# A change to a kernel

A Trainium2 kernel in raw Bass. Each change is traced through the code before it is run; then its result is given, and at the end why.

## The inputs

From the reference program:

~~~python
kernel_name = 'mk_decoder_preln_d1_seqx_r8_6490e1'
~~~

The reference program's inputs, by name, type and shape:

~~~text
x: float32 [16, 128, 256]
ctx_512: float32 [16, 128, 64]
L0_attn_Wr: float32 [256, 256]
L0_attn_br: float32 [256]
L0_attn_Wk: float32 [256, 256]
L0_attn_bk: float32 [256]
L0_attn_Wv: float32 [256, 256]
L0_attn_bv: float32 [256]
L0_attn_Wg: float32 [256, 256]
L0_attn_bg: float32 [256]
L0_attn_Wo: float32 [256, 256]
L0_attn_bo: float32 [256]
L0_attn_ln_g: float32 [256]
L0_attn_ln_b: float32 [256]
L0_attn_maa_k: float32 [256]
L0_attn_maa_v: float32 [256]
L0_attn_maa_r: float32 [256]
L0_attn_maa_g: float32 [256]
L0_attn_time_decay: float32 [32]
L0_attn_time_faaaa: float32 [32]
L0_xattn_Wq: float32 [256, 256]
L0_xattn_Wkv_expand: float32 [512, 64]
L0_xattn_Wout: float32 [256, 256]
L0_ffn_router_w: float32 [8, 256]
L0_ffn_w_gate: float32 [8, 256, 176]
L0_ffn_w_up: float32 [8, 256, 176]
L0_ffn_w_down: float32 [8, 176, 256]
L0_ffn_sw_gate: float32 [256, 704]
L0_ffn_sw_up: float32 [256, 704]
L0_ffn_sw_down: float32 [704, 256]
L0_ffn_shared_gate_w: float32 [256]
~~~

## The kernel

This version passes the check below. Parts that the changes do not touch are left out, as marked.

~~~python
from contextlib import ExitStack
import concourse.bass as bass
from concourse import mybir
F32 = mybir.dt.float32
F32R = mybir.dt.float32r
BF16 = mybir.dt.bfloat16
I32 = mybir.dt.int32
ALU = mybir.AluOpType
ACT = mybir.ActivationFunctionType
AX = mybir.AxisListType.X
P = 128
NEG = -1.0e30
def decoder_layer(nc, x, ctx_in, Wr, br, Wk, bk, Wv, bv, Wg, bg, Wo, bo, ln_g, ln_b,
                  maa_k, maa_v, maa_r, maa_g, time_decay, time_faaaa, Wq, Wkv, Wout,
                  router_w, w_gate, w_up, w_down, sw_gate, sw_up, sw_down, shared_gate_w, out):
    B, T, C = x.shape
    H = time_decay.shape[0]
    N = C // H
    L = ctx_in.shape[2]
    XH = 16
    XD = C // XH
    E, _, I = w_gate.shape
    SI = sw_gate.shape[1]
    KC = C // P
    GB = 4
    NG = B // GB
    GT = GB * T
    NR = E * I
    NF = NR + SI
    FB = -(-NF // P)
    FP = FB * P
    LN_EPS = 1e-5
    GN_EPS = 1e-5 * 64
    assert T == P and KC == 2 and GT == 512 and N == 8 and XD == 16 and NF - (FB - 1) * P == 64
    es = ExitStack()
    with es:
        def sb(name, shape, dt):
            return es.enter_context(nc.sbuf_tensor(name, shape, dt))
        def sem(name):
            return es.enter_context(nc.semaphore(name))
# ... lines 41 to 63 left out
        cols = sb("cols", [P, 9, KC], F32)
        BR, BK, BG, LNG, LNB, MR, MK, MV, MG = range(9)
        mhalf = sb("mhalf", [P, GB], F32)
        rev = sb("rev", [P, E], F32)
        AF = sb("AF", [P, 6216], F32)
        AR = sb("AR", [P, 5120], F32R)
# ... lines 70 to 75 left out
        headmean = sb("headmean", [P, P], F32)
        yc = sb("yc", [P, GT], F32)
# ... lines 78 to 87 left out
        def small(n, w):
            taken[0] += n * w
            return AF[:, taken[0] - n * w:taken[0]].rearrange("p (n w) -> p n w", n=n)
# ... lines 91 to 93 left out
        r_z, r_e, r_d, r_w = (small(GB, 2) for _ in range(4))
        cw, cr, cr2 = (small(GB, E + 1) for _ in range(3))
        def tokens(a):
            return AF[:, a:a + GB * C].rearrange("p (b c) -> p b c", b=GB)
        X = tokens(0)
        XX = AF[:, 0:1024].rearrange("p (k b t) -> p k b t", k=KC, b=GB)
        tok = tokens(1024)
        R0 = 2048
        xnT = AF[:, R0:R0 + KC * GB * (T + 1)].rearrange("p (k b t) -> p k b t", k=KC, b=GB)
        xm = AF[:, R0 + 1032:R0 + 2056].rearrange("p (s n) -> p s n", s=2)
        ring = AF[:, R0:R0 + 2048].rearrange("p (s n) -> p s n", s=4)
        gact = AF[:, 4104:5128].rearrange("p (k n) -> p k n", k=KC)
        xv = AF[:, 4104:5192].rearrange("p (b h d) -> p b h d", b=GB, h=XH)
        VW = 4 * N
        vpad = AF[:, 5192:6216].rearrange("p (s n) -> p s n", s=2)
        gn_tmp = ring[:, 3, :]
        def hl(a, n):
            return AR[:, a:a + 2 * n].rearrange("p (s n) -> p s n", s=2)
        mix = [hl(c * 1024, 512) for c in range(3)]
        rkst = [hl(3072 + n * 1024, 512) for n in range(2)]
        stage = [hl(2048 + n * 1024, 512) for n in range(2)]
        xT = AR[:, 0:2048].rearrange("p (s k n) -> p s k n", s=2, k=KC)
        cT = AR[0:L, 4096:5120].rearrange("p (s n) -> p s n", s=2)
        hT = [hl(2048 + s * 1024, 512) for s in range(2)]
        rbd = [AR[:, s * 2560:s * 2560 + 2048].rearrange("p (a j t) -> p a j t", a=4, j=4) for s in range(2)]
        kst4 = [AR[:, s * 2560 + 2048:s * 2560 + 2560].rearrange("p (a t) -> p a t", a=4) for s in range(2)]
        qst = [AR[:, s * 1024:s * 1024 + 512].rearrange("p (a t) -> p a t", a=4) for s in range(4)]
        kst = [AR[:, s * 1024 + 512:s * 1024 + 1024].rearrange("p (a t) -> p a t", a=4) for s in range(4)]
        rD = nc.dram_tensor("r_parts", (H, 4 * N, GT), F32, kind="Internal").ap()
        kD = nc.dram_tensor("k_parts", (H, 4 * N, GT), F32, kind="Internal").ap()
        qD = nc.dram_tensor("q_parts", (XH, 4 * XD, GT), F32, kind="Internal").ap()
        xkD = nc.dram_tensor("xk_parts", (XH, 4 * XD, GT), F32, kind="Internal").ap()
        PS = [es.enter_context(nc.psum_tensor(f"bank{i}", [P, 512], F32)) for i in range(8)]
# ... lines 127 to 163 left out
        rk_out = [sem("rk_out0"), sem("rk_out1")]
        v_ready = sem("v_ready")
        g_ready = sem("g_ready")
        vpad_zero = sem("vpad_zero")
        vpad_ready = sem("vpad_ready")
        rbd_zero = [sem("rbd_zero0"), sem("rbd_zero1")]
        wkv_in = [sem(f"wkv_in{s}") for s in range(2)]
        s_ready = sem("s_ready")
        pt_ready = sem("pt_ready")
        y_part = sem("y_part")
        y_copied = sem("y_copied")
        gn_mean = sem("gn_mean")
        gn_cent = sem("gn_cent")
        gn_sq = sem("gn_sq")
        gn_var = sem("gn_var")
        gn_eps = sem("gn_eps")
        gn_rstd = sem("gn_rstd")
        gn_scaled = sem("gn_scaled")
        y_gated = sem("y_gated")
        y_hi = sem("y_hi")
        y_lo = sem("y_lo")
        wo_ready = sem("wo_ready")
        xbo_ready = sem("xbo_ready")
        x1_ready = sem("x1_ready")
        ctx_turned = sem("ctx_turned")
        cT_hi = sem("cT_hi")
        cT_lo = sem("cT_lo")
        kp_ready = sem("kp_ready")
        vp_ready = sem("vp_ready")
        xv_one = sem("xv_one")
        xv_ready = sem("xv_ready")
        xT_hi = sem("xT_hi")
        xT_lo = sem("xT_lo")
# ... lines 197 to 220 left out
        c3_ready = sem("c3_ready")
        cw_turned = sem("cw_turned")
        cwT_ready = sem("cwT_ready")
        gate_ready = sem("gate_ready")
        up_ready = sem("up_ready")
        cwb_ready = sem("cwb_ready")
        silu_done = sem("silu_done")
        gu_done = sem("gu_done")
        h_done = sem("h_done")
        h_hi = sem("h_hi")
        h_lo = sem("h_lo")
        down_done = sem("down_done")
        x3_ready = sem("x3_ready")
        out_done = sem("out_done")
        PRIMED = 1
        R_EXP = 14
        R_STEPS = 25
        CONSTS = 4 + 4 + 3 + 1 + 3 * 4 + 1 + E + 3
        block = es.enter_context(nc.Block())
        SQ = [(Wr, wAh[:, 0], wAl[:, 0]), (Wk, wAh[:, 1], wAl[:, 1]), (Wv, wAh[:, 2], wAl[:, 2]),
              (Wg, wAh[:, 3], wAl[:, 3]), (Wo, wAh[:, 4], wAl[:, 4]),
              (Wq, wXh[:, 0], wXl[:, 0]), (Wout, wXh[:, 1], wXl[:, 1])]
        NSQ = len(SQ)
        def sq_raw(n):
            return AF[:, 4608 + (n % 2) * 512:5120 + (n % 2) * 512].rearrange("p (o i) -> p o i", o=KC)
        kv_raw = AF[:, 4352:4608].rearrange("p (o l) -> p o l", o=4)
        FW = []
        for hi_t, lo_t, we, ws in ((wGh, wGl, w_gate, sw_gate), (wUh, wUl, w_up, sw_up)):
            for k in range(KC):
                FW.append((hi_t[:, k, 0:NF], lo_t[:, k, 0:NF], NF,
                           [(0, NR, we[:, k * P:(k + 1) * P, :].rearrange("e p i -> p e i"), E),
                            (NR, NF, ws[k * P:(k + 1) * P, :], 0)]))
        wd = w_down.rearrange("e i h -> (e i) h")
        RB = NR // P
        SB = SI // P
# ... lines 256 to 259 left out
        NFW = len(FW)
        DMA_FW = [len(f[3]) for f in FW]
        def fw_raw(n):
            raw = AF[:, (n % 2) * NF:(n % 2) * NF + FW[n][2]]
            return raw.rearrange("p (j c) -> p j c", c=C) if len(FW[n][0].shape) == 3 else raw
        def fw_in(n):
            return 16 * sum(DMA_FW[m] for m in range(n % 2, n + 1, 2))
        tail_raw = AF[0:64, 4608:4608 + C]
        rw_raw = AF[0:E + 2, 5760:5760 + C]
        SMALL = 1 + 9 + 4 + 2
        @block.sync
        def _(sp):
            sp.dma_start(kv_raw, Wkv.rearrange("(o p) l -> p o l", p=P)).then_inc(small_in, 16)
            for n, v in ((BR, br), (BK, bk), (BG, bg), (LNG, ln_g), (LNB, ln_b), (MR, maa_r), (MK, maa_k), (MV, maa_v), (MG, maa_g)):
                with nc.allow_non_contiguous_dma(reason="256 values"):
                    sp.dma_start(cols[:, n, :], v.rearrange("(k p) -> p k", p=P)).then_inc(small_in, 16)
            sp.dma_start(td[:], time_decay.partition_broadcast(P)).then_inc(small_in, 16)
            sp.dma_start(tf[:], time_faaaa.partition_broadcast(P)).then_inc(small_in, 16)
# ... lines 278 to 300 left out
            with sp.Fori(0, NG) as g:
# ... lines 302 to 315 left out
                for u in range(8):
# ... lines 317 to 324 left out
                    for j in range(4):
                        src = bass.AP(rD.tensor, first + j * 32 * GT, [[GT, 32], [P * GT, 4], [1, T]])
                        sp.dma_start(rbd[s][32 * j:32 * j + 32, :, j, :].bitcast(F32), src).then_inc(wkv_in[s], 16)
                sp.wait_ge(y_part, g * 32 + 32)
                sp.dma_start(cx, ctx_in[bass.ds(g * GB, GB)].rearrange("b t c -> t b c")).then_inc(ctx_arrived, 16)
                for n in range(4):
# ... lines 331 to 350 left out
        def _(pool):
            done = [0]
            def made(ins):
                done[0] += 1
                ins.then_inc(consts, 1)
                pool.wait_ge(consts, done[0])
            for t in (ident, identb):
# ... lines 358 to 388 left out
            pool.wait_ge(dk_i, 1)
            pool.tensor_scalar(dist, dist, 0.0, None, ALU.max).then_inc(dk_p, 1)
            pool.wait_ge(dk_a, 1 + H)
            pool.affine_select(out=decay[:], in_=decay[:], compare_op=ALU.is_gt, fill=0.0, base=0,
# ... lines 393 to 399 left out
            for n in range(1, NFW, 2):
                pool.wait_ge(f_hi, n + 1)
                hi, lo, raw = FW[n][0], FW[n][1], fw_raw(n)
                pool.tensor_tensor(lo, raw, hi.bitcast(F32), ALU.subtract).then_inc(f_lo[1], 1)
            with pool.Fori(0, NG) as g:
                def layer_rstd(s):
                    pool.wait_ge(ln_mean, g * 12 + 4 * s + 4)
                    pool.sem_inc(waited_pool, 1)
                    pool.tensor_scalar(ve[:], mv[:, :, 1], LN_EPS, None, ALU.add).then_inc(ln_var, 1)
                    pool.wait_ge(ln_var, g * 3 + s + 1)
                    pool.tensor_tensor(rstd[:], ve[:], mhalf[:], ALU.pow).then_inc(ln_rstd, 1)
                layer_rstd(0)
                pool.wait_ge(x3_ready, g * 2 + PRIMED)
                pool.sem_inc(waited_pool, 1)
                pool.memset(AF[:, 5192:6216], 0.0).then_inc(vpad_zero, 1)
                pool.memset(xnT[:, :, :, 0:1], 0.0).then_inc(edge_zero, 1)
                for c in range(1, 8, 2):
                    pool.wait_ge(mix_hi, g * 8 + c + 1)
                    pool.tensor_tensor(mix[c % 3][:, 1, :], xm[:, c % 2, :], mix[c % 3][:, 0, :].bitcast(F32),
                                       ALU.subtract).then_inc(mix_lo[1], 1)
                pool.wait_ge(xres_in, g * 16 + 16)
                pool.tensor_tensor(X, X, boB[:].unsqueeze(1).to_broadcast([P, GB, C]), ALU.add).then_inc(xbo_ready, 1)
                pool.wait_ge(mix_used, g * 8 + 8)
                for m in range(2):
                    pool.wait_ge(rk_out[m], g * 128 + 128)
                pool.sem_inc(waited_pool, 1)
                pool.memset(AR[:, 2560:4608].bitcast(F32), 0.0).then_inc(rbd_zero[1], 2)
                for q in range(2):
                    pool.wait_ge(gn_eps, g * 2 + q + 1)
                    pool.tensor_tensor(gn_tmp, gn_tmp, mhalf[:, 0:1].to_broadcast([P, GT]), ALU.pow).then_inc(gn_rstd, 1)
                pool.wait_ge(y_lo, g * 2 + 2)
                pool.sem_inc(waited_pool, 1)
                pool.memset(xv[:, :, :, XD:XD + 1], 1.0).then_inc(xv_one, 1)
                pool.memset(c3, 0.0).then_inc(c3_zero, 1)
                layer_rstd(1)
                layer_rstd(2)
                for j in range(FB):
                    pool.wait_ge(h_hi, g * FB + j + 1)
                    pool.tensor_tensor(hT[j % 2][:, 1, :], ring[:, 2 + j % 2, :], hT[j % 2][:, 0, :].bitcast(F32),
                                       ALU.subtract).then_inc(h_lo, 1)
        @block.scalar
        def _(act):
            act.wait_ge(small_in, 16 * SMALL)
            act.activation(td[:], td[:], ACT.Exp).then_inc(dk_a, 1)
            act.wait_ge(dk_v, 2)
# ... lines 445 to 447 left out
            for n in range(NSQ):
                act.wait_ge(w_tp, n + 1)
                act.activation(SQ[n][1], PS[n % 2][:, :].rearrange("p (i o) -> p i o", i=KC), ACT.Copy).then_inc(w_hi, 1)
            act.wait_ge(w_tp, NSQ + 1)
            act.activation(wKh[:], PS[NSQ % 2][0:L, :], ACT.Copy).then_inc(w_hi, 1)
            act.wait_ge(w_tp, NSQ + 2)
            act.activation(wRh[:], PS[(NSQ + 1) % 2][:, 0:KC * (E + 2)].rearrange("p (k e) -> p k e", k=KC), ACT.Copy).then_inc(w_hi, 1)
            for n in range(NFW):
                act.wait_ge(f_in[n % 2], fw_in(n))
                act.activation(FW[n][0], fw_raw(n), ACT.Copy).then_inc(f_hi, 1)
            act.wait_ge(tail_in, 16)
            act.activation(wDh[0:64, FB - 1, :], tail_raw, ACT.Copy).then_inc(f_hi, 1)
            act.sem_inc(out_done, 16 * PRIMED)
            with act.Fori(0, NG) as g:
                act.wait_ge(xn_turned, g * 12 + 4 + PRIMED)
                act.activation(xnT[:, 0, :, 1:T + 1], PS[6][:, :].rearrange("p (b t) -> p b t", b=GB), ACT.Copy).then_inc(xnT_act, 1)
                def mix_part(c):
                    act.wait_ge(xm_ready, g * 8 + c + 1)
                    if c >= 3:
                        act.wait_ge(mix_used, g * 8 + c - 2)
                    act.activation(mix[c % 3][:, 0, :], xm[:, c % 2, :], ACT.Copy).then_inc(mix_hi, 1)
                def rk_part(n):
                    i, m = n // 2, n % 2
                    act.wait_ge(mix_used, g * 8 + 2 * i + 2)
                    if i:
                        act.wait_ge(rk_out[m], g * 128 + 64)
                    act.activation(rkst[m][:, 0, :], PS[2 * i + m][:, :], ACT.Identity,
                                   bias=cols[:, BR + i, m:m + 1]).then_inc(rk_hi, 1)
                for c in range(4):
                    mix_part(c)
# ... lines 478 to 482 left out
                rk_part(3)
                mix_part(6)
                mix_part(7)
                act.wait_ge(mix_used, g * 8 + 8)
                for m in range(2):
                    act.activation(gact[:, m, :], PS[2 + m][:, :], ACT.Silu, bias=cols[:, BG, m:m + 1]).then_inc(g_ready, 1)
                def pad_v(u):
                    half, b = u // 4, u % 4
                    if u == 0:
                        act.wait_ge(v_ready, g * 2 + 2)
                        act.wait_ge(vpad_zero, g + 1)
                    if u >= 2:
                        act.wait_ge(y_part, g * 32 + 4 * (u - 1))
                    act.activation(vpad[:, u % 2, :].rearrange("p (h n) -> p h n", n=VW)[:, :, 0:N],
                                   tok[:, b, half * P:(half + 1) * P].rearrange("p (h n) -> p h n", n=N), ACT.Copy).then_inc(vpad_ready, 1)
                def copy_y(q):
                    act.wait_ge(y_part, g * 32 + 16 * (q + 1))
                    if q:
                        act.wait_ge(y_gated, g * 2 + 1)
                    act.activation(yc[:], PS[4 + q][:, :], ACT.Copy).then_inc(y_copied, 1)
                def square_y(q):
                    act.wait_ge(gn_cent, g * 2 + q + 1)
                    act.activation(gn_tmp, yc[:], ACT.Square).then_inc(gn_sq, 1)
                def gated_hi(q):
                    act.wait_ge(y_gated, g * 2 + q + 1)
                    if q == 0:
                        act.wait_ge(s_ready, g * 32 + 28)
                    act.activation(xT[:, 0, q, :], gact[:, q, :], ACT.Copy).then_inc(y_hi, 1)
                for u in range(6):
                    pad_v(u)
                copy_y(0)
                pad_v(6)
                square_y(0)
                pad_v(7)
                gated_hi(0)
                copy_y(1)
                square_y(1)
                gated_hi(1)
                act.wait_ge(ctx_turned, g + 1)
                act.activation(cT[:, 0, :], PS[2][0:L, :], ACT.Copy).then_inc(cT_hi, 1)
                for m in range(2):
                    act.wait_ge(kp_ready, g * 2 + m + 1)
                    act.activation(stage[m][:, 0, :], PS[3 + m][:, :], ACT.Copy).then_inc(qk_hi, 1)
                act.wait_ge(xn_turned, g * 12 + 8 + PRIMED)
                for k in range(2):
                    act.activation(xT[:, 0, k, :], PS[6 + k][:, :], ACT.Copy).then_inc(xT_hi, 1)
                for m in range(2):
                    act.wait_ge(qp_ready, g * 2 + m + 1)
                    act.wait_ge(qk_out[m], g * 128 + 64)
                    act.activation(stage[m][:, 0, :], PS[m][:, :], ACT.Copy, scale=float(XD) ** -0.5).then_inc(qk_hi, 1)
                def turned_max(u):
                    act.wait_ge(nm_turned, g * 8 + u + 1)
                    act.activation(nmT[:, u % 2, :], PS[6 + u % 2][:, :].bitcast(BF16)[0:16, 0:P], ACT.Copy).then_inc(nmT_ready, 1)
                def exps(u):
                    for qd in (2 * u, 2 * u + 1):
                        act.wait_ge(t_ready, g * 16 + qd + 1)
                        if qd >= 4:
                            act.wait_ge(o_part, g * 16 + qd - 3)
                        act.activation(ring[:, qd % 4, :], PS[2 + qd % 2][:, :], ACT.Exp).then_inc(p_ready, 1)
                turned_max(0)
                for u in range(8):
# ... lines 544 to 547 left out
                for k in range(2):
                    act.activation(xT[:, 0, k, :], PS[6 + k][:, :], ACT.Copy).then_inc(yT_hi, 1)
                act.wait_ge(xn_turned, g * 12 + 12 + PRIMED)
                for k in range(2):
                    act.activation(xT[:, 0, k, :], PS[6 + k][:, :], ACT.Copy).then_inc(xT_hi, 1)
                act.wait_ge(r_step, g * R_STEPS + R_EXP)
                act.activation(r_e[:], r_z[:], ACT.Exp).then_inc(r_exp, 1)
                def silu(j):
                    act.wait_ge(gate_ready, g * FB + j + 1)
                    if j >= 2:
                        act.wait_ge(gu_done, g * FB + j - 1)
                    act.activation(ring[:, j % 2, :], PS[j % 2][:, :], ACT.Silu).then_inc(silu_done, 1)
                silu(0)
                silu(1)
                act.wait_ge(cw_turned, g + 1)
                act.activation(cwT, PS[5][:, :].bitcast(BF16)[0:96, 0:GT], ACT.Copy).then_inc(cwT_ready, 1)
                for j in range(FB):
                    act.wait_ge(h_done, g * FB + j + 1)
                    if j >= 2:
                        act.wait_ge(down_done, g * FB + j - 1)
                    act.activation(hT[j % 2][:, 0, :], ring[:, 2 + j % 2, :], ACT.Copy).then_inc(h_hi, 1)
                    if j + 2 < FB:
                        silu(j + 2)
# ... lines 571 to 573 left out
        def _(pe):
# ... lines 575 to 600 left out
            with pe.Fori(0, NG) as g:
                def three(out_ap, wh, wl, xh, xl, start, stop, skip=False):
                    mm(out_ap, wh, xh, start=start, stop=False, skip_group_check=skip)
                    mm(out_ap, wh, xl, start=False, stop=False, skip_group_check=skip)
                    return mm(out_ap, wl, xh, start=False, stop=stop, skip_group_check=skip)
                def turn_norm(s):
                    for b in range(GB):
                        pe.wait_ge(xn_ready, g * 12 + 4 * s + b + 1)
                        for k in range(KC):
                            last = nc.tensor.transpose(PS[6 + k][:, b * T:(b + 1) * T], tok[:, b, k * P:(k + 1) * P], ident[:])
                        last.then_inc(xn_turned, 1)
                pe.wait_ge(x3_ready, g * 2 + PRIMED)
                turn_norm(0)
                for i in range(4):
# ... lines 615 to 617 left out
                    for k in range(KC):
# ... lines 619 to 630 left out
                        else:
                            for m in range(2):
                                ms = slice(m * P, (m + 1) * P)
                                last = three(PS[base + m][:, :], wAh[:, i, k, ms], wAl[:, i, k, ms], hi, lo, k == 0, k == 1)
                        last.then_inc(mix_used, 1)
                def scores(p):
                    u, i = p // 4, p % 4
                    s = u % 2
                    if p == 0:
                        pe.wait_ge(v_ready, g * 2 + 2)
                        pe.wait_ge(g_ready, g * 2 + 2)
                    if p >= 4:
                        pe.wait_ge(pt_ready, g * 32 + p - 3)
                    if i == 0:
                        pe.wait_ge(wkv_in[s], g * 320 + 80 * (u // 2) + 80)
                    mm(PS[i][:, :], kst4[s][:, i, :], rbd[s][:, i, :, :], start=True, stop=True).then_inc(s_ready, 1)
                def mixed(p):
                    u, i = p // 4, p % 4
                    b, half = u % 4, u // 4
                    if i == 0:
                        pe.wait_ge(vpad_ready, g * 8 + u + 1)
                    pe.wait_ge(pt_ready, g * 32 + p + 1)
                    for j in range(4):
                        a = (4 * i + j) * VW - j * N
                        last = mm(PS[4 + half][32 * i:32 * i + 32, b * T:(b + 1) * T], vpad[:, u % 2, a:a + VW],
                                  ring[:, p % 3, j * T:(j + 1) * T], start=j == 0, stop=j == 3, skip_group_check=True)
                    last.then_inc(y_part, 1)
                def norm_mean(q):
                    pe.wait_ge(y_copied, g * 2 + q + 1)
                    mm(PS[6 + q][:, :], headmean[:], yc[:], start=True, stop=True).then_inc(gn_mean, 1)
                def norm_var(q):
                    pe.wait_ge(gn_sq, g * 2 + q + 1)
                    mm(PS[6 + q][:, :], headmean[:], gn_tmp, start=True, stop=True).then_inc(gn_var, 1)
                for p in range(32):
                    scores(p)
                    if p >= 2:
                        mixed(p - 2)
                    if p == 20:
                        norm_mean(0)
                    if p == 24:
                        norm_var(0)
                mixed(30)
                mixed(31)
                norm_mean(1)
                norm_var(1)
                def out_projection(wh, wl, done, hi_ready, lo_ready):
                    for b in range(GB):
                        t = slice(b * T, (b + 1) * T)
                        o = PS[b // 2][:, (b % 2) * C:(b % 2 + 1) * C]
                        for k in range(KC):
                            if b == 0:
                                pe.wait_ge(hi_ready, g * 2 + k + 1)
                                pe.wait_ge(lo_ready, g * 2 + k + 1)
                            mm(o, xT[:, 0, k, t], wh[:, k, :], start=(k == 0 and b % 2 == 0), stop=False, skip_group_check=True)
                            mm(o, xT[:, 0, k, t], wl[:, k, :], start=False, stop=False, skip_group_check=True)
                            last = mm(o, xT[:, 1, k, t], wh[:, k, :], start=False, stop=k == 1, skip_group_check=True)
                        if b % 2:
                            last.then_inc(done, 1)
                out_projection(wAh[:, 4], wAl[:, 4], wo_ready, y_hi, y_lo)
                pe.wait_ge(ctx_arrived, g * 16 + 16)
# ... lines 691 to 733 left out
                def turn_max(u):
                    pe.wait_ge(nm_step, g * 24 + 3 * u + 3)
                    if u >= 2:
                        pe.wait_ge(nmT_ready, g * 8 + u - 1)
                    nc.tensor.transpose(PS[6 + u % 2][:, :].bitcast(BF16)[0:16, 0:P], nm2[:, u % 2, :], identb[:]).then_inc(nm_turned, 1)
# ... lines 739 to 803 left out
                def gate_up(j):
                    js = slice(j * P, (j + 1) * P)
                    for bank, wh, wl, ready, used in ((PS[j % 2], wGh, wGl, gate_ready, silu_done),
                                                      (PS[2 + j % 2], wUh, wUl, up_ready, gu_done)):
                        if j >= 2:
                            pe.wait_ge(used, g * FB + j - 1)
                        for k in range(KC):
                            last = three(bank[:, :], wh[:, k, js], wl[:, k, js], xT[:, 0, k, :], xT[:, 1, k, :], k == 0, k == 1)
                        last.then_inc(ready, 1)
                def combine(j):
                    if j >= 2:
                        pe.wait_ge(h_done, g * FB + j - 1)
                    else:
                        pe.wait_ge(cwT_ready, g + 1)
                    mm(PS[4 + j % 2][:, :], selC[:, j * P:(j + 1) * P], cwT, start=True, stop=True).then_inc(cwb_ready, 1)
                def down(j):
                    pe.wait_ge(h_hi, g * FB + j + 1)
                    pe.wait_ge(h_lo, g * FB + j + 1)
                    hi, lo = hT[j % 2][:, 0, :], hT[j % 2][:, 1, :]
                    for b in range(GB):
                        t = slice(b * T, (b + 1) * T)
                        o = PS[6 + b // 2][:, (b % 2) * C:(b % 2 + 1) * C]
                        mm(o, hi[:, t], wDh[:, j, :], start=(j == 0 and b % 2 == 0), stop=False, skip_group_check=True)
                        mm(o, hi[:, t], wDl[:, j, :], start=False, stop=False, skip_group_check=True)
                        last = mm(o, lo[:, t], wDh[:, j, :], start=False, stop=j == FB - 1, skip_group_check=True)
                    last.then_inc(down_done, 1)
# ... lines 830 to 844 left out
        def _(dve):
            tt, ts, stt = nc.vector.tensor_tensor, nc.vector.tensor_scalar, nc.vector.scalar_tensor_tensor
            nc.vector.memset(rw_raw, 0.0).then_inc(dk_v, 1)
            dve.wait_ge(dk_a, 1)
            ts(td[:], td[:], 1.0e30, -1.0, ALU.min, ALU.mult).then_inc(dk_v, 1)
            for n in range(NSQ):
                dve.wait_ge(w_hi, n + 1)
                tt(SQ[n][2], PS[n % 2][:, :].rearrange("p (i o) -> p i o", i=KC), SQ[n][1].bitcast(F32), ALU.subtract).then_inc(w_lo, 1)
            dve.wait_ge(w_hi, NSQ + 1)
            tt(wKl[:], PS[NSQ % 2][0:L, :], wKh[:].bitcast(F32), ALU.subtract).then_inc(w_lo, 1)
            dve.wait_ge(w_hi, NSQ + 2)
            tt(wRl[:], PS[(NSQ + 1) % 2][:, 0:KC * (E + 2)].rearrange("p (k e) -> p k e", k=KC), wRh[:].bitcast(F32),
               ALU.subtract).then_inc(w_lo, 1)
            dve.wait_ge(dk_p, 2)
            for h in range(H):
                stt(decay[:, h, :], ident[:], tf[:, h:h + 1], decay[:, h, :], ALU.mult, ALU.add).then_inc(dk_v, 1)
            for n in range(0, NFW, 2):
                dve.wait_ge(f_hi, n + 1)
                tt(FW[n][1], fw_raw(n), FW[n][0].bitcast(F32), ALU.subtract).then_inc(f_lo[0], 1)
            dve.wait_ge(f_hi, NFW + 1)
            tt(wDl[0:64, FB - 1, :], tail_raw, wDh[0:64, FB - 1, :].bitcast(F32), ALU.subtract).then_inc(f_lo[0], 1)
            dve.wait_ge(dk_v, 2 + H)
            dve.wait_ge(consts, CONSTS)
            def pair(bank):
                return bank[:, :].rearrange("p (b c) -> p b c", b=2)
            dve.sem_inc(x3_ready, PRIMED)
            with dve.Fori(0, NG) as g:
                def layer_stats(s, src, lo=0, hi=GB):
                    for b in range(GB):
                        nc.vector.bn_stats(st[:, b, :], src[:, b, :]).then_inc(ln_stats, 1)
                    dve.wait_ge(ln_stats, g * 12 + 4 * s + GB)
                    dve.sem_inc(waited_dve, 1)
                    for b in range(GB):
                        nc.vector.bn_aggr(mv[:, b, :], st[:, b, :]).then_inc(ln_mean, 1)
                def layer_apply(s, src):
                    dve.wait_ge(ln_rstd, g * 3 + s + 1)
                    for b in range(GB):
                        ts(tok[:, b, :], src[:, b, :], mv[:, b, 0:1], rstd[:, b:b + 1], ALU.subtract, ALU.mult).then_inc(xn_ready, 1)
                dve.wait_ge(x_in, g * 16 + 16)
                layer_stats(0, tok)
# ... lines 885 to 889 left out
                dve.wait_ge(xnT_act, g + 1)
                tt(XX[:, 0], xnT[:, 0, :, 0:T], xnT[:, 0, :, 1:T + 1], ALU.subtract).then_inc(xx_ready, 1)
                dve.wait_ge(xnT_dve, g + 1)
                tt(XX[:, 1], xnT[:, 1, :, 0:T], xnT[:, 1, :, 1:T + 1], ALU.subtract).then_inc(xx_ready, 1)
                def mixed_input(c):
                    i, k = c // 2, c % 2
                    if c < 2:
                        dve.wait_ge(xx_ready, g * 2 + c + 1)
                    elif c % 2:
                        dve.wait_ge(mix_lo[1], g * 4 + c // 2)
                    else:
                        dve.wait_ge(mix_lo[0], g * 4 + c // 2)
                    stt(xm[:, c % 2, :].rearrange("p (b t) -> p b t", b=GB), XX[:, k], cols[:, MR + i, k:k + 1],
                        xnT[:, k, :, 1:T + 1], ALU.mult, ALU.add).then_inc(xm_ready, 1)
                def mixed_lo(c):
                    dve.wait_ge(mix_hi, g * 8 + c + 1)
                    tt(mix[c % 3][:, 1, :], xm[:, c % 2, :], mix[c % 3][:, 0, :].bitcast(F32), ALU.subtract).then_inc(mix_lo[0], 1)
                def rk_part(n):
                    i, m = n // 2, n % 2
                    dve.wait_ge(rk_hi, g * 4 + n + 1)
                    stt(rkst[m][:, 1, :], PS[2 * i + m][:, :], cols[:, BR + i, m:m + 1], rkst[m][:, 0, :].bitcast(F32),
                        ALU.add, ALU.subtract).then_inc(rk_lo, 1)
                mixed_input(0)
                mixed_input(1)
# ... lines 914 to 919 left out
                        rk_part(c - 2)
                        rk_part(c - 1)
                dve.wait_ge(mix_used, g * 8 + 6)
                for q in range(2):
                    tt(tok[:, 2 * q:2 * q + 2, :], pair(PS[q]), bvB[:].unsqueeze(1).to_broadcast([P, 2, C]), ALU.add).then_inc(v_ready, 1)
                dve.wait_ge(mix_used, g * 8 + 8)
                dve.sem_inc(waited_dve, 1)
                nc.vector.memset(AR[:, 0:2048].bitcast(F32), 0.0).then_inc(rbd_zero[0], 2)
                def weigh(p):
                    first = 16 * (p // 16) + 4 * (p % 4)
                    dve.wait_ge(s_ready, g * 32 + p + 1)
                    if p >= 3:
                        dve.wait_ge(y_part, g * 32 + p - 2)
                    tt(ring[:, p % 3, :].rearrange("p (j t) -> p j t", j=4), PS[p % 4][:, :].rearrange("p (j t) -> p j t", j=4),
                       decay[:, first:first + 4, :], ALU.mult).then_inc(pt_ready, 1)
                def center(q):
                    dve.wait_ge(gn_mean, g * 2 + q + 1)
                    tt(yc[:], yc[:], PS[6 + q][:, :], ALU.subtract).then_inc(gn_cent, 1)
                def add_eps(q):
                    dve.wait_ge(gn_var, g * 2 + q + 1)
                    ts(gn_tmp, PS[6 + q][:, :], GN_EPS, None, ALU.add).then_inc(gn_eps, 1)
                def scale_y(q):
                    dve.wait_ge(gn_rstd, g * 2 + q + 1)
                    stt(yc[:], yc[:], cols[:, LNG, q:q + 1], gn_tmp, ALU.mult, ALU.mult).then_inc(gn_scaled, 1)
                def gate_y(q):
                    dve.wait_ge(gn_scaled, g * 2 + q + 1)
                    stt(gact[:, q, :], yc[:], cols[:, LNB, q:q + 1], gact[:, q, :], ALU.add, ALU.mult).then_inc(y_gated, 1)
                def gated_lo(q):
                    dve.wait_ge(y_hi, g * 2 + q + 1)
                    tt(xT[:, 1, q, :], gact[:, q, :], xT[:, 0, q, :].bitcast(F32), ALU.subtract).then_inc(y_lo, 1)
                for p in range(32):
                    weigh(p)
                    if p == 21:
                        center(0)
                    if p == 25:
                        add_eps(0)
                    if p == 29:
                        scale_y(0)
                        gate_y(0)
                gated_lo(0)
                center(1)
                add_eps(1)
                scale_y(1)
                gate_y(1)
                gated_lo(1)
                dve.wait_ge(xbo_ready, g + 1)
                for q in range(2):
                    dve.wait_ge(wo_ready, g * 2 + q + 1)
                    tt(X[:, 2 * q:2 * q + 2, :], pair(PS[q]), X[:, 2 * q:2 * q + 2, :], ALU.add).then_inc(x1_ready, 1)
                dve.wait_ge(cT_hi, g + 1)
                tt(cT[:, 1, :], PS[2][0:L, :], cT[:, 0, :].bitcast(F32), ALU.subtract).then_inc(cT_lo, 1)
                dve.wait_ge(x1_ready, g * 2 + 2)
                layer_stats(1, X)
                for m in range(2):
                    dve.wait_ge(qk_hi, g * 4 + m + 1)
                    tt(stage[m][:, 1, :], PS[3 + m][:, :], stage[m][:, 0, :].bitcast(F32), ALU.subtract).then_inc(qk_lo, 1)
                dve.wait_ge(xv_one, g + 1)
                for q in range(2):
                    dve.wait_ge(vp_ready, g * 2 + q + 1)
                    nc.vector.tensor_copy(xv[:, 2 * q:2 * q + 2, :, 0:XD],
                                          PS[5 if q == 0 else 2][:, :].rearrange("p (b h d) -> p b h d", b=2, h=XH)).then_inc(xv_ready, 1)
                layer_apply(1, X)
                def norm_lo(s, done):
                    for k in range(2):
                        dve.wait_ge(xT_hi, g * 4 + 2 * (s - 1) + k + 1)
                        tt(xT[:, 1, k, :], PS[6 + k][:, :], xT[:, 0, k, :].bitcast(F32), ALU.subtract).then_inc(done, 1)
                norm_lo(1, xT_lo)
                for m in range(2):
                    dve.wait_ge(qk_hi, g * 4 + 2 + m + 1)
                    stt(stage[m][:, 1, :], PS[m][:, :], float(XD) ** -0.5, stage[m][:, 0, :].bitcast(F32), ALU.mult,
                        ALU.subtract).then_inc(qk_lo, 1)
                def maxima(u):
                    if u >= 2:
# ... lines 993 to 1000 left out
                    dve.wait_ge(nm_step, g * 24 + 3 * u + 1)
                    tt(nmr[:, u % 2, :], nm[:, u % 2, :], nm2[:, u % 2, 0:8], ALU.subtract).then_inc(nm_step, 1)
                    dve.wait_ge(nm_step, g * 24 + 3 * u + 2)
                    nc.vector.tensor_copy(nm2[:, u % 2, 8:16], nmr[:, u % 2, :]).then_inc(nm_step, 1)
                def attended(b):
                    dve.wait_ge(o_part, g * 16 + 4 * b + 4)
                    o = PS[4 + b % 2][:, 0:XH * (XD + 1)].rearrange("p (h d) -> p h d", h=XH)
                    nc.vector.reciprocal(rec[:, b % 2, :], o[:, :, XD]).then_inc(rec_ready, 1)
                    dve.wait_ge(rec_ready, g * 4 + b + 1)
                    tt(tok[:, b, :].rearrange("p (h d) -> p h d", h=XH), o[:, :, 0:XD], rec[:, b % 2, :].unsqueeze(2).to_broadcast([P, XH, XD]),
                       ALU.mult).then_inc(yo_ready, 1)
                for u in range(8):
                    maxima(u)
# ... lines 1014 to 1016 left out
                for k in range(2):
                    dve.wait_ge(yT_hi, g * 2 + k + 1)
                    tt(xT[:, 1, k, :], PS[6 + k][:, :], xT[:, 0, k, :].bitcast(F32), ALU.subtract).then_inc(yT_lo, 1)
                for q in range(2):
                    dve.wait_ge(wout_ready, g * 2 + q + 1)
                    tt(X[:, 2 * q:2 * q + 2, :], pair(PS[q]), X[:, 2 * q:2 * q + 2, :], ALU.add).then_inc(x2_ready, 1)
                dve.wait_ge(x2_ready, g * 2 + 2)
                layer_stats(2, X)
                layer_apply(2, X)
                norm_lo(2, xT_lo)
                steps = [0]
                def step(ins):
                    steps[0] += 1
                    ins.then_inc(r_step, 1)
                    dve.wait_ge(r_step, g * R_STEPS + steps[0])
                def over(a, n):
                    return a.unsqueeze(2).to_broadcast([P, GB, n])
# ... lines 1034 to 1063 left out
                for j in range(FB):
                    dve.wait_ge(silu_done, g * FB + j + 1)
                    dve.wait_ge(up_ready, g * FB + j + 1)
                    if j >= 2:
                        dve.wait_ge(h_lo, g * FB + j - 1)
                    tt(ring[:, 2 + j % 2, :], ring[:, j % 2, :], PS[2 + j % 2][:, :], ALU.mult).then_inc(gu_done, 1)
                    dve.wait_ge(cwb_ready, g * FB + j + 1)
                    dve.wait_ge(gu_done, g * FB + j + 1)
                    tt(ring[:, 2 + j % 2, :], ring[:, 2 + j % 2, :], PS[4 + j % 2][:, :], ALU.mult).then_inc(h_done, 1)
                dve.wait_ge(down_done, g * FB + FB)
                for q in range(2):
                    tt(X[:, 2 * q:2 * q + 2, :], pair(PS[6 + q]), X[:, 2 * q:2 * q + 2, :], ALU.add).then_inc(x3_ready, 1)
    return nc
INPUTS = ['x', 'ctx_512', 'L0_attn_Wr', 'L0_attn_br', 'L0_attn_Wk', 'L0_attn_bk', 'L0_attn_Wv', 'L0_attn_bv', 'L0_attn_Wg',
# ... lines 1078 to 1081 left out
def kernel(**inputs):
# ... lines 1083 to 1087 left out
    for name in INPUTS:
        a = np.ascontiguousarray(inputs[name])
        arrays[f"in_{name}"] = a
        args.append(nc.dram_tensor(f"in_{name}", a.shape, mybir.dt.from_np(a.dtype), kind="ExternalInput").ap())
    shape = inputs['x'].shape
    args.append(nc.dram_tensor("out_x", shape, F32, kind="ExternalOutput").ap())
# ... lines 1094 to 1097 left out
~~~

## The check

Each version is built for the chip and then run in the instruction-level simulator with its race detector on. The run must end, and the outputs must be finite and agree with the reference within bounds. A version can fail by a data race, a semaphore race, a deadlock, NaN or inf, wrong values, a read of memory that it has not written, or a refusal by the build. The simulator fills memory that was never written with NaN and refuses most reads of bytes that still belong to an earlier tile.

## Change 1, to the kernel above

~~~diff
--- before.py
+++ after.py
@@ -106,7 +106,8 @@
         xv = AF[:, 4104:5192].rearrange("p (b h d) -> p b h d", b=GB, h=XH)
         VW = 4 * N
         vpad = AF[:, 5192:6216].rearrange("p (s n) -> p s n", s=2)
-        gn_tmp = ring[:, 3, :]
+        QT = GT // 2
+        gn_x, gn_y = ring[:, 3, 0:QT], ring[:, 3, QT:GT]
         def hl(a, n):
             return AR[:, a:a + 2 * n].rearrange("p (s n) -> p s n", s=2)
         mix = [hl(c * 1024, 512) for c in range(3)]
@@ -176,9 +177,7 @@
         gn_cent = sem("gn_cent")
         gn_sq = sem("gn_sq")
         gn_var = sem("gn_var")
-        gn_eps = sem("gn_eps")
-        gn_rstd = sem("gn_rstd")
-        gn_scaled = sem("gn_scaled")
+        gn_step = sem("gn_step")
         y_gated = sem("y_gated")
         y_hi = sem("y_hi")
         y_lo = sem("y_lo")
@@ -233,6 +232,7 @@
         x3_ready = sem("x3_ready")
         out_done = sem("out_done")
         PRIMED = 1
+        GN_STEPS = 13
         R_EXP = 14
         R_STEPS = 25
         CONSTS = 4 + 4 + 3 + 1 + 3 * 4 + 1 + E + 3
@@ -424,9 +424,6 @@
                     pool.wait_ge(rk_out[m], g * 128 + 128)
                 pool.sem_inc(waited_pool, 1)
                 pool.memset(AR[:, 2560:4608].bitcast(F32), 0.0).then_inc(rbd_zero[1], 2)
-                for q in range(2):
-                    pool.wait_ge(gn_eps, g * 2 + q + 1)
-                    pool.tensor_tensor(gn_tmp, gn_tmp, mhalf[:, 0:1].to_broadcast([P, GT]), ALU.pow).then_inc(gn_rstd, 1)
                 pool.wait_ge(y_lo, g * 2 + 2)
                 pool.sem_inc(waited_pool, 1)
                 pool.memset(xv[:, :, :, XD:XD + 1], 1.0).then_inc(xv_one, 1)
@@ -495,28 +492,37 @@
                         act.wait_ge(y_part, g * 32 + 4 * (u - 1))
                     act.activation(vpad[:, u % 2, :].rearrange("p (h n) -> p h n", n=VW)[:, :, 0:N],
                                    tok[:, b, half * P:(half + 1) * P].rearrange("p (h n) -> p h n", n=N), ACT.Copy).then_inc(vpad_ready, 1)
-                def copy_y(q):
-                    act.wait_ge(y_part, g * 32 + 16 * (q + 1))
-                    if q:
-                        act.wait_ge(y_gated, g * 2 + 1)
-                    act.activation(yc[:], PS[4 + q][:, :], ACT.Copy).then_inc(y_copied, 1)
-                def square_y(q):
-                    act.wait_ge(gn_cent, g * 2 + q + 1)
-                    act.activation(gn_tmp, yc[:], ACT.Square).then_inc(gn_sq, 1)
+                def copy_y(e):
+                    act.wait_ge(y_part, g * 32 + 8 * (e + 1))
+                    if e >= 2:
+                        act.wait_ge(y_gated, g * 4 + e - 1)
+                    h = slice((e % 2) * QT, (e % 2 + 1) * QT)
+                    act.activation(yc[:, h], PS[4 + e % 2][:, 0:QT], ACT.Copy).then_inc(y_copied, 1)
+                def square_y(e):
+                    act.wait_ge(gn_cent, g * 4 + e + 1)
+                    if e:
+                        act.wait_ge(y_gated, g * 4 + e)
+                    act.activation(gn_x, yc[:, (e % 2) * QT:(e % 2 + 1) * QT], ACT.Square).then_inc(gn_sq, 1)
                 def gated_hi(q):
-                    act.wait_ge(y_gated, g * 2 + q + 1)
+                    act.wait_ge(y_gated, g * 4 + 2 * q + 2)
                     if q == 0:
                         act.wait_ge(s_ready, g * 32 + 28)
                     act.activation(xT[:, 0, q, :], gact[:, q, :], ACT.Copy).then_inc(y_hi, 1)
-                for u in range(6):
+                for u in range(4):
                     pad_v(u)
                 copy_y(0)
-                pad_v(6)
                 square_y(0)
-                pad_v(7)
-                gated_hi(0)
+                pad_v(4)
+                pad_v(5)
                 copy_y(1)
                 square_y(1)
+                pad_v(6)
+                pad_v(7)
+                copy_y(2)
+                square_y(2)
+                gated_hi(0)
+                copy_y(3)
+                square_y(3)
                 gated_hi(1)
                 act.wait_ge(ctx_turned, g + 1)
                 act.activation(cT[:, 0, :], PS[2][0:L, :], ACT.Copy).then_inc(cT_hi, 1)
@@ -646,33 +652,35 @@
                     mm(PS[i][:, :], kst4[s][:, i, :], rbd[s][:, i, :, :], start=True, stop=True).then_inc(s_ready, 1)
                 def mixed(p):
                     u, i = p // 4, p % 4
-                    b, half = u % 4, u // 4
+                    b, e = u % 4, p // 8
+                    if p % 8 == 0 and e >= 2:
+                        pe.wait_ge(y_copied, g * 4 + e - 1)
                     if i == 0:
                         pe.wait_ge(vpad_ready, g * 8 + u + 1)
                     pe.wait_ge(pt_ready, g * 32 + p + 1)
                     for j in range(4):
                         a = (4 * i + j) * VW - j * N
-                        last = mm(PS[4 + half][32 * i:32 * i + 32, b * T:(b + 1) * T], vpad[:, u % 2, a:a + VW],
+                        last = mm(PS[4 + e % 2][32 * i:32 * i + 32, (b % 2) * T:(b % 2 + 1) * T], vpad[:, u % 2, a:a + VW],
                                   ring[:, p % 3, j * T:(j + 1) * T], start=j == 0, stop=j == 3, skip_group_check=True)
                     last.then_inc(y_part, 1)
-                def norm_mean(q):
-                    pe.wait_ge(y_copied, g * 2 + q + 1)
-                    mm(PS[6 + q][:, :], headmean[:], yc[:], start=True, stop=True).then_inc(gn_mean, 1)
-                def norm_var(q):
-                    pe.wait_ge(gn_sq, g * 2 + q + 1)
-                    mm(PS[6 + q][:, :], headmean[:], gn_tmp, start=True, stop=True).then_inc(gn_var, 1)
+                def norm_mean(e):
+                    pe.wait_ge(y_copied, g * 4 + e + 1)
+                    mm(PS[6 + e % 2][:, 0:QT], headmean[:], yc[:, (e % 2) * QT:(e % 2 + 1) * QT], start=True, stop=True).then_inc(gn_mean, 1)
+                def norm_var(e):
+                    pe.wait_ge(gn_sq, g * 4 + e + 1)
+                    mm(PS[6 + e % 2][:, 0:QT], headmean[:], gn_x, start=True, stop=True).then_inc(gn_var, 1)
                 for p in range(32):
                     scores(p)
                     if p >= 2:
                         mixed(p - 2)
-                    if p == 20:
-                        norm_mean(0)
-                    if p == 24:
-                        norm_var(0)
+                    if p >= 10 and p % 8 == 2:
+                        norm_mean((p - 10) // 8)
+                    if p >= 12 and p % 8 == 4:
+                        norm_var((p - 12) // 8)
                 mixed(30)
                 mixed(31)
-                norm_mean(1)
-                norm_var(1)
+                norm_mean(3)
+                norm_var(3)
                 def out_projection(wh, wl, done, hi_ready, lo_ready):
                     for b in range(GB):
                         t = slice(b * T, (b + 1) * T)
@@ -932,35 +940,54 @@
                         dve.wait_ge(y_part, g * 32 + p - 2)
                     tt(ring[:, p % 3, :].rearrange("p (j t) -> p j t", j=4), PS[p % 4][:, :].rearrange("p (j t) -> p j t", j=4),
                        decay[:, first:first + 4, :], ALU.mult).then_inc(pt_ready, 1)
-                def center(q):
-                    dve.wait_ge(gn_mean, g * 2 + q + 1)
-                    tt(yc[:], yc[:], PS[6 + q][:, :], ALU.subtract).then_inc(gn_cent, 1)
-                def add_eps(q):
-                    dve.wait_ge(gn_var, g * 2 + q + 1)
-                    ts(gn_tmp, PS[6 + q][:, :], GN_EPS, None, ALU.add).then_inc(gn_eps, 1)
-                def scale_y(q):
-                    dve.wait_ge(gn_rstd, g * 2 + q + 1)
-                    stt(yc[:], yc[:], cols[:, LNG, q:q + 1], gn_tmp, ALU.mult, ALU.mult).then_inc(gn_scaled, 1)
-                def gate_y(q):
-                    dve.wait_ge(gn_scaled, g * 2 + q + 1)
-                    stt(gact[:, q, :], yc[:], cols[:, LNB, q:q + 1], gact[:, q, :], ALU.add, ALU.mult).then_inc(y_gated, 1)
+                def center(e):
+                    h = slice((e % 2) * QT, (e % 2 + 1) * QT)
+                    dve.wait_ge(gn_mean, g * 4 + e + 1)
+                    tt(yc[:, h], yc[:, h], PS[6 + e % 2][:, 0:QT], ALU.subtract).then_inc(gn_cent, 1)
+                def norm_step(e, n):
+                    q, h = e // 2, slice((e % 2) * QT, (e % 2 + 1) * QT)
+                    gn_t = PS[6 + e % 2][:, QT:GT]
+                    if n == 0:
+                        dve.wait_ge(gn_var, g * 4 + e + 1)
+                        ins = ts(gn_x, PS[6 + e % 2][:, 0:QT], GN_EPS, None, ALU.add)
+                    else:
+                        dve.wait_ge(gn_step, g * (4 * GN_STEPS) + e * GN_STEPS + n)
+                        if n == 1:
+                            ins = ts(gn_y.bitcast(I32), gn_x.bitcast(I32), 1, None, ALU.logical_shift_right)
+                        elif n == 2:
+                            ins = ts(gn_y.bitcast(I32), gn_y.bitcast(I32), -1.0, float(0x5F3759DF), ALU.mult, ALU.add)
+                        elif n == 12:
+                            ins = stt(yc[:, h], yc[:, h], cols[:, LNG, q:q + 1], gn_y, ALU.mult, ALU.mult)
+                        elif n % 3 == 0:
+                            ins = stt(gn_t, gn_y, -0.5, gn_x, ALU.mult, ALU.mult)
+                        elif n % 3 == 1:
+                            ins = tt(gn_t, gn_t, gn_y, ALU.mult)
+                        else:
+                            ins = stt(gn_y, gn_t, 1.5, gn_y, ALU.add, ALU.mult)
+                    ins.then_inc(gn_step, 1)
+                def gate_y(e):
+                    q, h = e // 2, slice((e % 2) * QT, (e % 2 + 1) * QT)
+                    dve.wait_ge(gn_step, g * (4 * GN_STEPS) + (e + 1) * GN_STEPS)
+                    stt(gact[:, q, h], yc[:, h], cols[:, LNB, q:q + 1], gact[:, q, h], ALU.add, ALU.mult).then_inc(y_gated, 1)
                 def gated_lo(q):
                     dve.wait_ge(y_hi, g * 2 + q + 1)
                     tt(xT[:, 1, q, :], gact[:, q, :], xT[:, 0, q, :].bitcast(F32), ALU.subtract).then_inc(y_lo, 1)
+                def norm_steps(e, n0, n1):
+                    for n in range(n0, n1):
+                        norm_step(e, n)
+                    if n1 == GN_STEPS:
+                        gate_y(e)
                 for p in range(32):
                     weigh(p)
-                    if p == 21:
-                        center(0)
-                    if p == 25:
-                        add_eps(0)
-                    if p == 29:
-                        scale_y(0)
-                        gate_y(0)
+                    if p >= 11 and p % 8 == 3:
+                        center((p - 11) // 8)
+                    e, r = (p - 13) // 8, (p - 13) % 8
+                    if p >= 13 and r < 5:
+                        norm_steps(e, 3 * r, min(3 * r + 3, GN_STEPS))
+                norm_steps(2, 9, GN_STEPS)
+                center(3)
                 gated_lo(0)
-                center(1)
-                add_eps(1)
-                scale_y(1)
-                gate_y(1)
+                norm_steps(3, 0, GN_STEPS)
                 gated_lo(1)
                 dve.wait_ge(xbo_ready, g + 1)
                 for q in range(2):
~~~

### Trace

1. Hunks in order.
- `gn_tmp` becomes `gn_x`, `gn_y`: halves of `ring[:, 3, :]`, `QT` = 256.
- `gn_eps`, `gn_rstd`, `gn_scaled` become `gn_step`; `GN_STEPS = 13`.
- Pool: the `pow` loop and its `gn_eps` waits go.
- ACT: `copy_y`, `square_y` per quarter e; `gated_hi` count; new order.
- PE: `mixed` writes `PS[4 + e % 2]` columns 0:256 with a new `y_copied` wait; `norm_mean`, `norm_var` write `PS[6 + e % 2][:, 0:QT]`.
- DVE: `center`, `norm_step` (Newton iteration, scratch `gn_t = PS[6 + e % 2][:, QT:GT]`), `gate_y`, new order.

2. Layout. With p = 8e..8e+7, u is 2e or 2e+1, b = u % 4, and the channel half is u // 4 = e // 2. For e=0, b is 0,1 and h = 0:256. For e=1, b is 2,3 and h = 256:512. For e=2, b is 0,1 of half 1. `q = e // 2` and h match `gact[:, q, h]`. Columns `(b % 2) * T` cover 0:256, and i = 0..3 covers all 128 partitions, so `copy_y` reads only written PSUM.

3. Counts per trip. `y_copied`, `gn_mean`, `gn_cent`, `gn_sq`, `gn_var`, `y_gated` are 4 each.
- PE calls `norm_mean` at p = 10, 18, 26 and `norm_var` at p = 12, 20, 28, plus e=3 in the tail.
- DVE calls `center` at p = 11, 19, 27.
- Steps for e=0 run at p = 13..17, with r=4 giving (12, 13) and then `gate_y`. For e=1 they run at p = 21..25. For e=2 they run at p = 29, 30, 31 (n = 0..8), and the tail gives 9..12.
- `gn_step` reaches 52 = `4 * GN_STEPS`. Each step n ≥ 1 waits for `e*13 + n`, the completion of step n−1, so the same-engine reads are ordered.

4. Deadlock? `pad_v(u)` needs `y_part` ≥ 4(u−1) and is needed by `mixed(4u)`, issued at p = 4u+2.
- `copy_y(0)` needs `y_part` 8, from `mixed(7)` at p=9. `square_y(0)` needs `center(0)`, after `weigh(11)` and `norm_mean(0)` (p=10). `pad_v(4)` follows and is needed at p=18. `norm_var(0)` at p=12 gets its square.
- `copy_y(1)` needs 16 (p=17). `square_y(1)` needs `center(1)` at DVE p=19 and `y_gated` 1 at DVE p=17. `weigh(19)` needs `scores(19)` and `y_part` 17, from `mixed(16)` at p=18, which needs `pad_v(4)`, already issued. `pad_v(6)` is needed at p=26.
- `copy_y(2)` needs 24 (p=25) and `y_gated` 1. `square_y(2)` needs `center(2)`. `weigh(27)` needs `mixed(24)`, which needs `pad_v(6)` and `y_copied` 2, both earlier.
- `gated_hi(0)` needs `y_gated` 2 (DVE p=25). `copy_y(3)` needs 32. `center(3)` follows `norm_mean(3)`. `square_y(3)` needs `y_gated` 3, which comes before `center(3)` on DVE.
No cycle forms.

5. Banks 4 and 5. `mixed(16)` rewrites bank 4 after `pe.wait_ge(y_copied, g * 4 + 1)`, and `mixed(24)` waits for 2 for bank 5. `copy_y(e)` waits for all eight writes of its quarter while PE writes the other bank. That wait is the closing line.

6. Banks 6 and 7: can PE write while DVE uses `gn_t`? The Trainium skill, "PSUM — Partial Sum Buffer", says two engines collide on one bank and quadrant even at disjoint columns.
- `norm_var(e)` follows `gn_sq`, then `gn_cent`, so `center(e)` has finished. Step 0 waits on `gn_var`.
- `norm_mean(2)` writes bank 6 after `y_copied` 3. `copy_y(2)` waited for `y_gated` 1, which follows all 13 steps of e=0.
- `norm_mean(3)` follows `copy_y(3)` and `y_gated` 2 in the same way.
- `norm_mean(1)` meets only the previous trip's use of bank 7, behind `pe.wait_ge(x3_ready, ...)` and the chain through `turn_norm(0)`.
- After the section, `out_projection` waits on `y_lo` 2, after `gate_y(3)`, so later PE writes to 6/7 come behind.

7. SBUF reuse.
- `square_y(e)` overwrites `gn_x` after `y_gated` ≥ e, so the steps of e−1 have finished.
- Step 0 overwrites `gn_x` after `norm_var` read it (`gn_var`).
- Step 1 of e overwrites `gn_y`, last read by step 12 of e−1, and waits for a count above that step.
- `copy_y(e)` rewrites `yc[:, h]` after `gate_y(e − 2)`, by waiting on `y_gated` e−1.
- `center` overwrites `yc` after `gn_mean`.
- `gated_hi(q)` waits for 2q+2, both halves.
- `weigh` uses ring slots 0..2 only.
- `xT[:, 0, 0, :]` is AR 0:512, in `rbd[0]`, read by `scores(24)` (u=6, i=0), and the `s_ready` 28 wait covers it. `gated_lo(0)` writes AR 1024:1536, read by `scores(26)`, behind `y_hi`.
Every first read has a writer: `gn_y` at n=1, `gn_t` at n=3.

8. Removed Pool block. The `rbd_zero[1]` memset is now followed by `pool.wait_ge(y_lo, g * 2 + 2)`, which comes later than the dropped `gn_eps` waits. The `xv` memset is therefore still ordered behind the last use of `gact`.

9. Legality. n=3 has two SBUF inputs and an fp32 PSUM output. n=4 and n=5 each have one PSUM input, `gn_t`. The same page allows VectorE one PSUM tensor input and 4-byte writes. All operands start at partition 0.

10. Arithmetic.
- n=2 computes `0x5F3759DF − (bits >> 1)` in fp32. Near 1e9 the spacing is 64 to 128 integer units, about 1e-5 relative in the seed, which is harmless.
- The iteration is t = −0.5·y·x, t = t·y, y = (t + 1.5)·y, which is correct Newton. Three rounds (n = 3..11) take the 3.4% seed error to about 2e-3, then 5e-6, then fp32 level.
- x ≥ `GN_EPS` = 6.4e-4 > 0.
- n=1 needs a raw-bit shift. The Trainium skill, "DVE: scalar operands, raw-bit mode, write accounting and state across instructions", says logical shifts are exact on the lane in that mode and that an immediate is then a raw 32-bit pattern. The integer `1` fits this. If it were encoded as fp32 1.0, the shift would saturate to 0, the seed would be about 1.3e19, and Newton would overflow. How the builder encodes it the Trainium skill does not say.

11. `attend`, `key_scores`, `maxima`, `query_scores` and `kernel` are partly left out, and nothing here rests on them.

12. Weighing. No race, cycle or unwritten read was found. The riskiest new access is `norm_mean(2)` writing bank 6, which DVE used as `gn_t`. It is closed by `act.wait_ge(y_gated, g * 4 + e - 1)` in `copy_y`, carried through `y_copied`. The remaining doubt is the handling of the int32 shift and multiply at build time. The forecast is a pass.

Verdict before the run: it passes the check (chance of passing: 72 in 100).

### Result

The version passed the check.

## Why change 1 passed

A near version failed with a data race:

~~~text
PsumBankConflict: PSUM bank conflict (core 0): Activation READ(bank4) and the earlier PE WRITE(bank4) both use PSUM bank 4, partitions 0-31, and nothing orders them: the earlier instruction is PE instruction #149 and engine Activation is only synchronized with PE instructions through #144.
Prior Instruction I-1345 :  PE Matmult out=[dt.float32@bank4_set+256:[[512, 32], [1, 128]]] in=[dt.float32@AF_set+3456:[[6216, 128], [1, 128]], dt.float32@AF_set+5264:[[6216, 128], [1, 32]]] start_tensor_calc=False stop_tensor_calc=True tile_size=(128, 32) tile_position=(0, 0)  update:S[y_part]++1
[cut]
~~~

From that version to this one:

~~~diff
--- before.py
+++ after.py
@@ -498,5 +498,5 @@
                         act.wait_ge(y_gated, g * 4 + e - 1)
                     h = slice((e % 2) * QT, (e % 2 + 1) * QT)
-                    act.activation(yc[:, h], PS[4 + e // 2][:, h], ACT.Copy).then_inc(y_copied, 1)
+                    act.activation(yc[:, h], PS[4 + e % 2][:, 0:QT], ACT.Copy).then_inc(y_copied, 1)
                 def square_y(e):
                     act.wait_ge(gn_cent, g * 4 + e + 1)
@@ -653,5 +653,7 @@
                 def mixed(p):
                     u, i = p // 4, p % 4
-                    b, half = u % 4, u // 4
+                    b, e = u % 4, p // 8
+                    if p % 8 == 0 and e >= 2:
+                        pe.wait_ge(y_copied, g * 4 + e - 1)
                     if i == 0:
                         pe.wait_ge(vpad_ready, g * 8 + u + 1)
@@ -659,5 +661,5 @@
                     for j in range(4):
                         a = (4 * i + j) * VW - j * N
-                        last = mm(PS[4 + half][32 * i:32 * i + 32, b * T:(b + 1) * T], vpad[:, u % 2, a:a + VW],
+                        last = mm(PS[4 + e % 2][32 * i:32 * i + 32, (b % 2) * T:(b % 2 + 1) * T], vpad[:, u % 2, a:a + VW],
                                   ring[:, p % 3, j * T:(j + 1) * T], start=j == 0, stop=j == 3, skip_group_check=True)
                     last.then_inc(y_part, 1)
~~~

The weak spot is `copy_y(e)`, which now reads a quarter of the result while PE is already writing the next quarter. The Trainium skill, "PSUM — Partial Sum Buffer", states the rule: two engines on one bank and quadrant collide even at disjoint columns.

The near version kept `PS[4 + half]`, so quarters 0 and 1 shared bank 4. The write I-1345 is the last matmul of `mixed(8)`. With b = 2 the output column is 256. The ring offset is 2048 + 1024 + 384 = 3456, and the `vpad` offset is 5192 + 72 = 5264. The read is `copy_y(0)`, whose only wait is `y_part` 8, met by `mixed(7)`; `copy_y(1)` waits for 16, which already covers `mixed(8)`. That fits #144, with `scores(10)` and four matmuls leading to #149. In the kernel before the change, `copy_y(q)` waited for `16 * (q + 1)`, when the whole bank was finished.

This version writes `PS[4 + e % 2]` and reads `PS[4 + e % 2][:, 0:QT]`, so PE fills bank 5 while ACT reads bank 4. A bank is reused two quarters later, behind `pe.wait_ge(y_copied, g * 4 + e - 1)`: count 1 before `mixed(16)` and count 2 before `mixed(24)`. That wait adds no ordering of its own: PE has already waited for the same counts in `norm_mean(0)` at p = 10 and `norm_mean(1)` at p = 18, ahead of `mixed(16)` at p = 18 and `mixed(24)` at p = 26. The alternating banks are what remove the reported fault. No run with alternating banks and without that wait is shown.

The trace in hindsight. Step 5 decided it, with the alternating banks. It missed that the `y_copied` wait in `mixed` repeats one that PE has already passed in `norm_mean`, so that line does not close the reuse alone. Step 12 ranked bank 6 as riskiest, but the near run failed on bank 4.

Step 6 is false in "meets only the previous trip's use of bank 7". `turn_norm(0)` writes `PS[6 + k]` with k = 1 in the same trip. Its reader is not printed and likely lies in the left-out DVE lines ahead of the `xnT_dve` wait, so that item rested on unseen code.

Step 10 left the encoding of the shift amount open. The pass settles the build and the simulator's handling of the int32 shift and multiply, and settles nothing about the chip.

To carry over. When a PSUM evacuation is split into smaller pieces so that it starts earlier, check which bank and quadrant PE writes while each piece is read, since disjoint columns do not separate them. Where pieces alternate banks, check that the first matmul reusing a bank waits for the copy that emptied it.
